# A change to a kernel

A Trainium2 kernel in Tile. Each change is traced through the code before it is run; then its result is given, and at the end why.

## The inputs

From the reference program:

~~~python
kernel_name = 'mk_recurrent_d2_jaxref_r4_4890a3'
~~~

The reference program's inputs, by name, type and shape:

~~~text
L0_attn_x: float32 [4, 1024, 512]
L0_attn_Wqkv: float32 [512, 1536]
L0_attn_bqkv: float32 [1536]
L0_attn_Wout: float32 [512, 512]
L0_attn_bout: float32 [512]
L0_attn_slopes: float32 [16]
L0_ffn_w_fc: float32 [2048, 512]
L0_ffn_w_proj: float32 [512, 2048]
L1_attn_wq: float32 [512, 512]
L1_attn_wk: float32 [512, 512]
L1_attn_wv: float32 [512, 512]
L1_attn_wo: float32 [512, 512]
L1_ffn_wq_gate: int32 [1408, 512]
L1_ffn_s_gate: float32 [1408]
L1_ffn_wq_up: int32 [1408, 512]
L1_ffn_s_up: float32 [1408]
L1_ffn_wq_down: int32 [512, 1408]
L1_ffn_s_down: float32 [512]
~~~

## The kernel

This version passes the check below. Parts that the changes do not touch are left out, as marked.

~~~python
# ... lines 1 to 4 stand in the diff
import concourse.tile as tile
from concourse import mybir
from concourse.masks import make_identity
# ... lines 8 to 13 stand in the diff
P = 128
B, N, D = 4, 1024, 512
NT = B * N
H, HD = 16, 32
KD = D // P
NTILE = NT // P
BLK = 512
TPB = BLK // P
NBLK = NT // BLK
FF0 = 2048
FF1 = 1408
NH1 = FF1 // P
QB = 128.0
QEPS = 1e-6
@with_exitstack
def kernel_body(ctx, tc, ins, out):
# ... lines 30 to 46 stand in the diff
    nc.vector.memset(ones, 1.0)
    eps5 = const.tile([P, 1], F32, tag="eps5", name="eps5")
# ... lines 49 to 54 stand in the diff
    def moments(pool, src, dst, name):
        n = src.shape[1] // 512
        bs = pool.tile([P, n, 6], F32, tag=f"bs{n}", name=f"bs_{name}")
        for c in range(n):
            nc.vector.bn_stats(bs[:, c, :], src[:, c * 512 : (c + 1) * 512])
        nc.vector.bn_aggr(dst, bs.rearrange("p c s -> p (c s)"))
    def inv_std(v, eps):
        nc.scalar.activation(v, v, AF.Sqrt, bias=eps)
        nc.vector.reciprocal(v, v)
    def transpose_to(dst, src, name, on_scalar):
        t = tr(f"tr_{name}")
        for k in range(4):
            nc.tensor.transpose(t[:, k, :], src[:, k * P : (k + 1) * P], ident)
        if on_scalar:
            nc.scalar.copy(dst, t)
        else:
            nc.vector.tensor_copy(dst, t)
    with ExitStack() as es:
        wp = es.enter_context(tc.tile_pool(name="a0w", bufs=1, reuse_waits="tile"))
        p2 = es.enter_context(tc.tile_pool(name="a0", bufs=2, reuse_waits="tile"))
        xt = {}
        def load_x(blk):
            for i in range(TPB):
                t = blk * TPB + i
                xt[t] = p2.tile([P, D], F32, tag="x", name=f"x0_{t}", bufs=6)
                nc.sync.dma_start(out=xt[t], in_=x_t[t])
        load_x(0)
        wqkv = []
        for k in range(KD):
            w = wp.tile([P, 3 * D], F32, tag=f"wqkv{k}", name=f"wqkv{k}")
            nc.sync.dma_start(out=w, in_=ins["Wqkv"][k * P : (k + 1) * P, :])
            wqkv.append(w)
        bqk = wp.tile([P, 8], F32, tag="bqk", name="bqk")
        nc.sync.dma_start(out=bqk, in_=ins["bqk"])
        vb = wp.tile([P, D], F32, tag="vb", name="vb")
        nc.sync.dma_start(out=vb, in_=ins["bv"].partition_broadcast(P))
        slb = wp.tile([P, H], F32, tag="slb", name="slb")
        nc.sync.dma_start(out=slb, in_=ins["slopes"].partition_broadcast(P))
        slp = wp.tile([P, 4], F32, tag="slp", name="slp")
        nc.sync.dma_start(out=slp, in_=ins["slopes_p"])
        bdmask = wp.tile([P, P], F32, tag="bdmask", name="bdmask")
        nc.sync.dma_start(out=bdmask, in_=ins["c_bdmask"])
        kj = wp.tile([P, 1], F32, tag="kj", name="kj")
        nc.sync.dma_start(out=kj, in_=ins["c_kj"])
        boutb = wp.tile([P, D], F32, tag="boutb", name="boutb")
        nc.sync.dma_start(out=boutb, in_=ins["bout"].partition_broadcast(P))
        wout = wp.tile([P, KD, D], F32, tag="wout", name="wout")
        nc.sync.dma_start(out=wout, in_=ins["Wout"].rearrange("(k p) n -> p k n", p=P))
        dec = wp.tile([P, H, P], F32, tag="dec", name="dec")
        qdec = wp.tile([P, 4, P], F32, tag="qdec", name="qdec")
        kdec = wp.tile([P, H], F32, tag="kdec", name="kdec")
        blkdec = wp.tile([P, 4], F32, tag="blkdec", name="blkdec")
        with tc.tile_pool(name="decw", bufs=1) as dp:
            cst = dp.tile([P, 3, P], F32, tag="cst", name="cst")
            nc.sync.dma_start(out=cst, in_=ins["c_decay"])
            nc.vector.tensor_scalar(slb, slb, -1.0, None, ALU.mult)
            nc.vector.tensor_scalar(slp, slp, -1.0, None, ALU.mult)
            for h in range(H):
                nc.scalar.activation(dec[:, h, :], cst[:, 0, :], AF.Exp, scale=slb[:, h : h + 1])
            nc.vector.tensor_tensor(
                dec, dec, cst[:, 1, None, :].to_broadcast([P, H, P]), ALU.mult
            )
            for g in range(4):
                nc.scalar.activation(qdec[:, g, :], cst[:, 2, :], AF.Exp, scale=slp[:, g : g + 1])
            nc.scalar.activation(kdec, slb, AF.Exp, scale=kj)
            nc.scalar.activation(blkdec, slp, AF.Exp, scale=float(P))
        state = [wp.tile([P, TPB + 1, P], F32, tag=f"st{g}", name=f"state{g}") for g in range(4)]
        def prep(blk):
            st = st0[blk]
            xnT = p2.tile([P, KD, BLK], F32, tag="xnT", name=f"xnT0_{blk}")
            for i in range(TPB):
                t = blk * TPB + i
                moments(p2, xt[t], st[:, i, 0:2], f"a{t}")
            inv_std(st[:, :, 1], eps5)
            for i in range(TPB):
                t = blk * TPB + i
                xn = p2.tile([P, D], F32, tag="xn", name=f"xn0_{t}")
                nc.vector.tensor_scalar(
                    xn, xt.pop(t), st[:, i, 0:1], st[:, i, 1:2], ALU.subtract, ALU.mult
                )
                moments(p2, xn, st[:, i, 2:4], f"b{t}")
                transpose_to(xnT[:, :, i * P : (i + 1) * P], xn, f"x0_{t}", True)
            inv_std(st[:, :, 3], eps6)
            return xnT
        def values(blk, xnT):
            v = p2.tile([P, TPB, D], F32, tag="v", name=f"v0_{blk}", bufs=1)
            for i in range(TPB):
                a = acc(f"v0ps_{blk}_{i}")
                for k in range(KD):
                    nc.tensor.matmul(
                        a, lhsT=xnT[:, k, i * P : (i + 1) * P], rhs=wqkv[k][:, 2 * D : 3 * D],
                        start=(k == 0), stop=(k == KD - 1),
                    )
                nc.vector.tensor_tensor(v[:, i, :], a, vb, ALU.add)
            return v
        def project(blk, g, xnT, v):
            nm = f"{blk}_{g}"
            qT = p2.tile([P, BLK], F32, tag="qT", name=f"qT0_{nm}")
            kT = p2.tile([P, BLK], F32, tag="kT", name=f"kT0_{nm}")
            for which, dst in ((1, kT), (0, qT)):
                a = acc(f"qk0_{nm}_{which}")
                c0 = which * D + g * P
                for k in range(KD):
                    nc.tensor.matmul(
                        a, lhsT=wqkv[k][:, c0 : c0 + P], rhs=xnT[:, k, :],
                        start=(k == 0), stop=(k == KD - 1),
                    )
                b0 = which * 4 + g
                nc.scalar.activation(dst, a, AF.Identity, bias=bqk[:, b0 : b0 + 1])
            qd = p2.tile([P, TPB, P], F32, tag="qd", name=f"qd0_{nm}")
            nc.gpsimd.tensor_tensor(
                qd, qT.rearrange("p (c i) -> p c i", i=P),
                qdec[:, g, None, :].to_broadcast([P, TPB, P]), ALU.mult,
            )
            kps = tr(f"k0t_{nm}")
            for i in range(TPB):
                nc.tensor.transpose(kps[:, i, :], kT[:, i * P : (i + 1) * P], ident)
            kd = p2.tile([P, TPB, P], F32, tag="kd", name=f"kd0_{nm}")
            nc.vector.tensor_tensor(
                kd.rearrange("p c (r d) -> p c r d", d=HD),
                kps.rearrange("p c (r d) -> p c r d", d=HD),
                kdec[:, None, 4 * g : 4 * g + 4, None].to_broadcast([P, TPB, 4, HD]),
                ALU.mult,
            )
            u = acc(f"u0_{nm}")
            for i in range(TPB):
# ... lines 181 to 186 left out
            if not fresh:
                nc.gpsimd.tensor_copy(s[:, 0, :], s[:, TPB, :])
            nc.vector.tensor_tensor(
                s[:, 1:, :], u.rearrange("p (c e) -> p c e", e=P),
                bdmask[:, None, :].to_broadcast([P, TPB, P]), ALU.mult,
            )
            for i in range(1 if fresh else 0, TPB):
                nc.vector.scalar_tensor_tensor(
                    s[:, i + 1, :], s[:, i, :], blkdec[:, g : g + 1], s[:, i + 1, :],
                    ALU.mult, ALU.add,
                )
            return qT, kT, qd
        def attend(blk, g, v, qT, kT, qd):
            nm = f"{blk}_{g}"
            fresh = blk % 2 == 0
            pts = []
            for pair in range(2):
                sc = big(f"sc0_{nm}_{pair}")
                for rr in range(2):
                    r0 = (2 * pair + rr) * HD
                    for i in range(TPB):
                        nc.tensor.matmul(
                            sc[:, rr, i * P : (i + 1) * P],
                            lhsT=kT[r0 : r0 + HD, i * P : (i + 1) * P],
                            rhs=qT[r0 : r0 + HD, i * P : (i + 1) * P],
                            start=True, stop=True,
                        )
                pt = p2.tile([P, 2, TPB, P], F32, tag="pt", name=f"pt0_{nm}_{pair}", bufs=3)
                h0 = 4 * g + 2 * pair
                for rr in range(2):
                    nc.vector.tensor_tensor(
                        pt[:, rr], sc[:, rr].rearrange("p (c i) -> p c i", i=P),
                        dec[:, h0 + rr, None, :].to_broadcast([P, TPB, P]), ALU.mult,
                    )
                pts.append(pt)
            o = acc(f"o0_{nm}")
            for i in range(TPB):
                cols = slice(i * P, (i + 1) * P)
                first = fresh and i == 0
                if not first:
                    nc.tensor.matmul(
                        o[:, cols], lhsT=state[g][:, i, :], rhs=qd[:, i, :], start=True, stop=False
                    )
                for r in range(4):
                    h = 4 * g + r
                    nc.tensor.matmul(
                        o[r * HD : (r + 1) * HD, cols],
                        lhsT=v[:, i, h * HD : (h + 1) * HD], rhs=pts[r // 2][:, r % 2, i, :],
                        start=first, stop=True,
                    )
            oT = p2.tile([P, BLK], F32, tag="oT", name=f"oT0_{nm}", bufs=5)
            nc.scalar.copy(oT, o)
            return oT
        def output(blk, oTs):
            for i in range(TPB):
                a = acc(f"wo0_{blk}_{i}")
# ... lines 243 to 247 left out
                nc.vector.tensor_tensor(xs[blk * TPB + i], a, boutb, ALU.add)
        xnT = prep(0)
        for blk in range(NBLK):
            if blk + 1 < NBLK:
                load_x(blk + 1)
            v = values(blk, xnT)
            nxt = project(blk, 0, xnT, v)
            oTs = []
            xnT_next = None
            for g in range(4):
                cur = nxt
                if g < 3:
                    nxt = project(blk, g + 1, xnT, v)
                elif blk + 1 < NBLK:
                    xnT_next = prep(blk + 1)
                oTs.append(attend(blk, g, v, *cur))
            output(blk, oTs)
            xnT = xnT_next
    with ExitStack() as es:
        wp = es.enter_context(tc.tile_pool(name="f0w", bufs=1, reuse_waits="tile"))
        p2 = es.enter_context(tc.tile_pool(name="f0", bufs=2, reuse_waits="tile"))
        nfc, npj = KD, FF0 // P
        wfc = [wp.tile([P, FF0], F32, tag=f"wfc{k}", name=f"wfc{k}") for k in range(nfc)]
        wpj = [wp.tile([P, 4, D], F32, tag=f"wpj{k}", name=f"wpj{k}") for k in range(npj // 4)]
# ... lines 272 to 278 left out
        def ternarize(tiles, name):
            part = wp.tile([P, 4], F32, tag=f"part_{name}", name=f"part_{name}")
            for k, w in enumerate(tiles):
                nc.vector.tensor_reduce(
                    part[:, k : k + 1], w, AX.X, ALU.add, apply_absolute_value=True
                )
            tot = acc(f"tot_{name}")
            nc.tensor.matmul(tot[:, :4], lhsT=ones, rhs=part, start=True, stop=True)
            gam = wp.tile([P, 4], F32, tag=f"gam_{name}", name=f"gam_{name}")
            nc.vector.tensor_reduce(gam[:, 0:1], tot[:, :4], AX.X, ALU.add)
            nc.vector.tensor_scalar(gam[:, 0:1], gam[:, 0:1], 1.0 / (FF0 * D), None, ALU.mult)
            nc.vector.tensor_scalar(gam[:, 1:2], gam[:, 0:1], QEPS, 0.5, ALU.add, ALU.mult)
            nc.vector.tensor_scalar(gam[:, 2:3], gam[:, 1:2], -1.0, None, ALU.mult)
            nc.vector.tensor_scalar(gam[:, 3:4], gam[:, 0:1], 1.0 / QB, None, ALU.mult)
            for k, w in enumerate(tiles):
                neg = p2.tile([P, FF0], F32, tag="h", name=f"neg_{name}_{k}", bufs=3)
                nc.vector.tensor_scalar(neg, w, gam[:, 2:3], None, ALU.is_lt)
                nc.vector.scalar_tensor_tensor(w, w, gam[:, 1:2], neg, ALU.is_gt, ALU.subtract)
            return gam[:, 3:4]
        def quantize(xv, gam):
            nc.vector.tensor_reduce(gam[:, 0:1], xv, AX.X, ALU.max, apply_absolute_value=True)
            nc.vector.reciprocal(gam[:, 1:2], gam[:, 0:1])
            nc.vector.tensor_scalar(xv, xv, gam[:, 1:2], QB, ALU.mult, ALU.mult)
            nc.vector.tensor_scalar(xv, xv, QB - QEPS, -QB + QEPS, ALU.min, ALU.max)
        x0 = {}
        def load_x0(t):
            x0[t] = p2.tile([P, D], F32, tag="x", name=f"x0f_{t}", bufs=3)
            nc.sync.dma_start(out=x0[t], in_=x_t[t])
        load_x0(0)
        g_fc = ternarize(wfc, "fc")
        g_pj = ternarize([w.rearrange("p c n -> p (c n)") for w in wpj], "pj")
        def norm_in(t):
            st = st0[t // TPB]
            i = t % TPB
            xq = p2.tile([P, D], F32, tag="xq", name=f"xq_{t}")
            nc.gpsimd.tensor_scalar(
                xq, x0[t], st[:, i, 0:1], st[:, i, 1:2], ALU.subtract, ALU.mult
            )
            nc.vector.tensor_scalar(xq, xq, st[:, i, 2:3], st[:, i, 3:4], ALU.subtract, ALU.mult)
            gam = p2.tile([P, 3], F32, tag="gam1", name=f"gam1_{t}", bufs=3)
            quantize(xq, gam)
            nc.vector.tensor_scalar(gam[:, 2:3], gam[:, 0:1], g_fc, None, ALU.mult)
            xqT = p2.tile([P, KD, P], F32, tag="xqT", name=f"xqT_{t}")
            transpose_to(xqT, xq, f"xq_{t}", True)
            return xqT, gam[:, 2:3]
        def fc(t, xqT, sc):
            h = p2.tile([P, FF0], F32, tag="h", name=f"h_{t}", bufs=3)
            for half in range(2):
                a = big(f"fc_{t}_{half}")
                for c in range(2):
                    c0 = (2 * half + c) * 512
                    for k in range(KD):
                        nc.tensor.matmul(
                            a[:, c, :], lhsT=xqT[:, k, :], rhs=wfc[k][:, c0 : c0 + 512],
                            start=(k == 0), stop=(k == KD - 1),
                        )
                nc.scalar.activation(
                    h[:, half * 1024 : (half + 1) * 1024], a.rearrange("p c n -> p (c n)"),
                    AF.Gelu, scale=sc,
                )
            mv = p2.tile([P, 2], F32, tag="mv", name=f"mv_{t}", bufs=3)
            moments(p2, h, mv, f"h{t}")
            inv_std(mv[:, 1:2], eps6)
            nc.vector.tensor_scalar(h, h, mv[:, 0:1], mv[:, 1:2], ALU.subtract, ALU.mult)
            gam = p2.tile([P, 3], F32, tag="gam2", name=f"gam2_{t}", bufs=3)
            quantize(h, gam)
            nc.vector.tensor_scalar(gam[:, 2:3], gam[:, 0:1], g_pj, 0.5, ALU.mult, ALU.mult)
            return h, gam[:, 2:3]
        def proj(t, h, hsc):
            def hT_of(q):
                hT = p2.tile([P, 4, P], F32, tag="hT", name=f"hT0_{t}_{q}", bufs=4)
                transpose_to(hT, h[:, q * 512 : (q + 1) * 512], f"h_{t}_{q}", q % 2 == 0)
                return hT
            d = acc(f"pj_{t}")
            hT = hT_of(0)
            for q in range(4):
                nxt = hT_of(q + 1) if q < 3 else None
                for c in range(4):
                    nc.tensor.matmul(
                        d, lhsT=hT[:, c, :], rhs=wpj[q][:, c, :],
                        start=(q == 0 and c == 0), stop=(q == 3 and c == 3),
                    )
                hT = nxt
            th = p2.tile([P, D], F32, tag="th", name=f"th0_{t}")
            nc.scalar.activation(th, d, AF.Tanh, scale=hsc)
# ... lines 364 to 369 stand in the diff
            if t + 1 < NTILE:
                load_x0(t + 1)
            hq = fc(t, *cur)
            if t + 1 < NTILE:
                cur = norm_in(t + 1)
            if pending is not None:
# ... lines 376 to 386 stand in the diff
            nc.sync.dma_start(out=W[n], in_=ins[n + "T"].rearrange("(k p) n -> p k n", p=P))
        rot = wp.tile([P, P], F32, tag="rot", name="rot")
# ... lines 389 to 469 stand in the diff
                        a, lhsT=yT[g, qh][:, c0 : c0 + P], rhs=W["wo"][:, g, :],
# ... lines 471 to 526 stand in the diff
        nc.sync.dma_start(out=sg, in_=ins["s_gate"])
        su = wp.tile([P, NH1], F32, tag="su", name="su")
        nc.sync.dma_start(out=su, in_=ins["s_up"])
        sdb = wp.tile([P, D], F32, tag="sdb", name="sdb")
        nc.sync.dma_start(out=sdb, in_=ins["s_down"].partition_broadcast(P))
        sg2 = wp.tile([P, NH1], F32, tag="sg2", name="sg2")
        nc.vector.tensor_scalar(sg2, sg, 0.5, None, ALU.mult)
        sgu = wp.tile([P, NH1], F32, tag="sgu", name="sgu")
        nc.vector.tensor_tensor(sgu, sg2, su, ALU.mult)
        wg, wu, wd = [], [], []
        for c in range(NH1):
            for n, lst in (("gate", wg), ("up", wu)):
                q = p2.tile([P, KD, P], I32, tag="wint", name=f"{n}_int{c}", bufs=4)
                nc.sync.dma_start(
                    out=q,
                    in_=ins[f"wq_{n}T"][:, c * P : (c + 1) * P].rearrange("(k p) n -> p k n", p=P),
                )
                w = wp.tile([P, KD, P], F32, tag=f"w{n}{c}", name=f"w{n}{c}")
                nc.vector.tensor_scalar(w, q, -128.0, None, ALU.add)
                lst.append(w)
        for c in range(NH1):
            q = p2.tile([P, D], I32, tag="wint", name=f"down_int{c}", bufs=4)
            nc.sync.dma_start(out=q, in_=ins["wq_downT"][c * P : (c + 1) * P, :])
# ... lines 550 to 563 stand in the diff
        def gated(blk, xnT):
            hs = []
            for c in range(NH1):
                gu = big(f"gu_{blk}_{c}")
                for n, w in enumerate((wg, wu)):
                    for k in range(KD):
                        nc.tensor.matmul(
                            gu[:, n, :], lhsT=w[c][:, k, :], rhs=xnT[:, k, :],
                            start=(k == 0), stop=(k == KD - 1),
                        )
                h = p2.tile([P, BLK], F32, tag="h", name=f"h1_{blk}_{c}", bufs=14)
                nc.scalar.activation(h, gu[:, 0, :], AF.Tanh, scale=sg2[:, c : c + 1])
                nc.vector.scalar_tensor_tensor(h, h, 1.0, gu[:, 0, :], ALU.add, ALU.mult)
                nc.vector.scalar_tensor_tensor(
                    h, h, sgu[:, c : c + 1], gu[:, 1, :], ALU.mult, ALU.mult
                )
                hs.append(h)
            return hs
        def down(blk, hs):
            for i in range(TPB):
                t = blk * TPB + i
                s = p2.tile([P, D], F32, tag="s", name=f"s1_{t}")
                nc.sync.dma_start(out=s, in_=s1_t[t])
                d = acc(f"dn_{t}")
                for c in range(NH1):
                    nc.tensor.matmul(
                        d, lhsT=hs[c][:, i * P : (i + 1) * P], rhs=wd[c],
                        start=(c == 0), stop=(c == NH1 - 1),
                    )
                th = p2.tile([P, D], F32, tag="th", name=f"th1_{t}")
# ... lines 594 to 600 stand in the diff
            hs = gated(blk, xnT)
            if blk + 1 < NBLK:
                xnT = prep2(blk + 1)
            down(blk, hs)
def _constants():
    f32 = np.float32
    j = np.arange(P)
    diff = j[None, :] - j[:, None]
    decay = np.stack([np.maximum(diff, 0), diff >= 0, np.broadcast_to(j, (P, P))], 1).astype(f32)
    bdmask = (j[:, None] // HD == j[None, :] // HD).astype(f32)
    kj = (P - j).astype(f32)[:, None]
    half, quarter = HD // 2, HD // 4
    rot = np.zeros((P, P), f32)
    inv = (f32(1.0) / f32(10000.0) ** (np.arange(0, HD, 2, dtype=f32) / f32(HD))).astype(f32)
    ang = np.arange(N, dtype=f32)[:, None] * inv[None, :]
    rope = np.zeros((P, 2, N), f32)
    for f in range(P):
        i = f % HD
        if i >= half:
            rope[f, 0] = 1.0
            continue
        low = i < quarter
        rot[f + quarter if low else f - quarter, f] = 1.0
        rope[f, 0] = np.cos(ang[:, i])
        rope[f, 1] = -np.sin(ang[:, i]) if low else np.sin(ang[:, i])
    return {"c_decay": decay, "c_bdmask": bdmask, "c_kj": kj, "c_rot": rot, "c_rope": rope}
def kernel(
    L0_attn_x, L0_attn_Wqkv, L0_attn_bqkv, L0_attn_Wout, L0_attn_bout, L0_attn_slopes,
    L0_ffn_w_fc, L0_ffn_w_proj, L1_attn_wq, L1_attn_wk, L1_attn_wv, L1_attn_wo,
    L1_ffn_wq_gate, L1_ffn_s_gate, L1_ffn_wq_up, L1_ffn_s_up, L1_ffn_wq_down, L1_ffn_s_down,
):
    import concourse.bacc as bacc
    from concourse.bass_utils import run_bass_kernel_spmd
    a = np.asarray
    bqkv = a(L0_attn_bqkv)
    given = {
        "x": a(L0_attn_x).reshape(NT, D),
        "Wqkv": a(L0_attn_Wqkv),
        "bqk": bqkv[: 2 * D].reshape(8, P).T,
        "bv": bqkv[2 * D :],
        "Wout": a(L0_attn_Wout),
        "bout": a(L0_attn_bout),
        "slopes": a(L0_attn_slopes),
        "slopes_p": np.repeat(a(L0_attn_slopes), HD).reshape(4, P).T,
        "w_fcT": a(L0_ffn_w_fc).T,
        "w_projT": a(L0_ffn_w_proj).T,
        "wqT": a(L1_attn_wq).T,
        "wkT": a(L1_attn_wk).T,
        "wvT": a(L1_attn_wv).T,
        "woT": a(L1_attn_wo).T,
        "wq_gateT": a(L1_ffn_wq_gate).T,
        "wq_upT": a(L1_ffn_wq_up).T,
        "wq_downT": a(L1_ffn_wq_down).T,
        "s_gate": a(L1_ffn_s_gate).reshape(NH1, P).T,
        "s_up": a(L1_ffn_s_up).reshape(NH1, P).T,
        "s_down": a(L1_ffn_s_down),
        **_constants(),
    }
    nc = bacc.Bacc("TRN2", target_bir_lowering=False, num_devices=1)
    arrays, ins = {}, {}
    for name, v in given.items():
        v = np.ascontiguousarray(v)
        arrays[f"in_{name}"] = v
        ins[name] = nc.dram_tensor(
            f"in_{name}", v.shape, mybir.dt.from_np(v.dtype), kind="ExternalInput"
        ).ap()
    out = nc.dram_tensor("out", (NT, D), F32, kind="ExternalOutput").ap()
    with tile.TileContext(nc) as tc:
        kernel_body(tc, ins, out)
    r = run_bass_kernel_spmd(nc, [arrays], core_ids=[0])
    return r.results[0]["out"].reshape(B, N, D)
~~~

## The check

Each version is built for the chip and then run in the instruction-level simulator with its race detector on. The run must end, and the outputs must be finite and agree with the reference within bounds. A version can fail by a data race, a semaphore race, a deadlock, NaN or inf, wrong values, a read of memory that it has not written, or a refusal by the build. The simulator fills memory that was never written with NaN and refuses most reads of bytes that still belong to an earlier tile. Tile gives a tile its slot at its first write; tiles of one tag take their slots in the order in which the code first writes them, while other ready work may be reordered; a deadlock over slots is found when the kernel is built.

## Change 1, to the kernel above

~~~diff
--- before.py
+++ after.py
@@ -1,4 +1,5 @@
 import math
+from collections import deque
 from contextlib import ExitStack
 import numpy as np
 import concourse.bass as bass
@@ -8,6 +9,7 @@
 from concourse._compat import with_exitstack
 F32 = mybir.dt.float32
 I32 = mybir.dt.int32
+BF16 = mybir.dt.bfloat16
 AF = mybir.ActivationFunctionType
 ALU = mybir.AluOpType
 AX = mybir.AxisListType
@@ -30,17 +32,18 @@
     nc = tc.nc
     PSUM = bass.MemoryType.PSUM
     const = ctx.enter_context(tc.tile_pool(name="const", bufs=1))
-    xs_pool = ctx.enter_context(tc.tile_pool(name="xs", bufs=1))
-    psum = ctx.enter_context(tc.tile_pool(name="psum", bufs=2, space=PSUM))
     dram = ctx.enter_context(tc.tile_pool(name="dram", bufs=1, space=bass.MemoryType.DRAM))
     x_t = ins["x"].rearrange("(t p) d -> t p d", p=P)
     out_t = out.rearrange("(t p) d -> t p d", p=P)
+    psum = None
     def big(name):
         return psum.tile([P, 2, 512], F32, tag="big", name=name)
     def acc(name):
         return psum.tile([P, 512], F32, tag="acc", name=name)
     def tr(name):
         return psum.tile([P, 4, P], F32, tag="tr", name=name)
+    x1 = dram.tile([NT, D], F32, tag="x1", name="x1")
+    x1_t = x1.rearrange("(t p) d -> t p d", p=P)
     ident = const.tile([P, P], F32, tag="ident", name="ident")
     make_identity(nc, ident)
     ones = const.tile([P, P], F32, tag="ones", name="ones")
@@ -49,6 +52,11 @@
     nc.vector.memset(eps5, 1e-5)
     eps6 = const.tile([P, 1], F32, tag="eps6", name="eps6")
     nc.vector.memset(eps6, 1e-6)
+    layer0 = ctx.enter_context(ExitStack())
+    psum = layer0.enter_context(
+        tc.tile_pool(name="psum0", bufs=2, space=PSUM, reuse_waits="tile")
+    )
+    xs_pool = layer0.enter_context(tc.tile_pool(name="xs", bufs=1, reuse_waits="tile"))
     xs = [xs_pool.tile([P, D], F32, tag=f"xs{t}", name=f"xs{t}") for t in range(NTILE)]
     st0 = [const.tile([P, TPB, 4], F32, tag=f"st0_{i}", name=f"st0_{i}") for i in range(NBLK)]
     st1 = [const.tile([P, TPB, 2], F32, tag=f"st1_{i}", name=f"st1_{i}") for i in range(NBLK)]
@@ -364,6 +372,7 @@
             nc.vector.scalar_tensor_tensor(th, th, 1.0, d, ALU.add, ALU.mult)
             nc.vector.scalar_tensor_tensor(xs[t], th, hsc, xs[t], ALU.mult, ALU.mult)
             nc.gpsimd.tensor_tensor(xs[t], xs[t], x0.pop(t), ALU.add)
+            nc.sync.dma_start(out=x1_t[t], in_=xs[t])
         cur = norm_in(0)
         pending = None
         for t in range(NTILE):
@@ -376,11 +385,17 @@
                 proj(t - 1, *pending)
             pending = hq
         proj(NTILE - 1, *pending)
+    layer0.close()
     s1 = dram.tile([NT, D], F32, tag="s1", name="s1")
     s1_t = s1.rearrange("(t p) d -> t p d", p=P)
     with ExitStack() as es:
+        pp = es.enter_context(
+            tc.tile_pool(name="psuma", bufs=1, space=PSUM, reuse_waits="tile")
+        )
         wp = es.enter_context(tc.tile_pool(name="a1w", bufs=1, reuse_waits="tile"))
         p2 = es.enter_context(tc.tile_pool(name="a1", bufs=2, reuse_waits="tile"))
+        def ring(name):
+            return pp.tile([P, 2, 512], F32, tag="ring", name=name, bufs=3)
         W = {}
         for n in ("wv", "wk", "wq", "wo"):
             W[n] = wp.tile([P, KD, D], F32, tag=n, name=n)
@@ -389,81 +404,91 @@
         nc.sync.dma_start(out=rot, in_=ins["c_rot"])
         cs = wp.tile([P, 2, N], F32, tag="cs", name="cs")
         nc.sync.dma_start(out=cs, in_=ins["c_rope"])
+        onesb = wp.tile([P, P], BF16, tag="onesb", name="onesb")
+        nc.vector.tensor_copy(onesb, ones)
+        identb = wp.tile([P, P], BF16, tag="identb", name="identb")
+        nc.vector.tensor_copy(identb, ident)
+        pieces = []
+        for i in range(2):
+            m3 = wp.tile([P, TPB, P], BF16, tag=f"m3_{i}", name=f"m3_{i}")
+            nc.vector.memset(m3, 0.0)
+            pieces.append(m3)
         TB = N // P
         QKS = 1.0 / math.sqrt(HD)
+        xnTs = {}
         def prep1(b):
             xnT = p2.tile([P, KD, N], F32, tag="xnT", name=f"xnT1_{b}", bufs=1)
+            xnTs[b] = xnT
             for half in range(2):
                 st = st1[2 * b + half]
+                xt = []
                 for i in range(TPB):
                     t = b * TB + half * TPB + i
-                    moments(p2, xs[t], st[:, i, :], f"c{t}")
+                    x = p2.tile([P, D], F32, tag="x", name=f"x1_{t}", bufs=5)
+                    nc.sync.dma_start(out=x, in_=x1_t[t])
+                    moments(p2, x, st[:, i, :], f"c{t}")
+                    xt.append(x)
                 inv_std(st[:, :, 1], eps5)
                 for i in range(TPB):
                     j = half * TPB + i
                     t = b * TB + j
                     xn = p2.tile([P, D], F32, tag="xn", name=f"xn1_{t}")
                     nc.vector.tensor_scalar(
-                        xn, xs[t], st[:, i, 0:1], st[:, i, 1:2], ALU.subtract, ALU.mult
-                    )
-                    transpose_to(xnT[:, :, j * P : (j + 1) * P], xn, f"x1_{t}", i % 2 == 0)
-            return xnT
-        def heads_in(b, g, xnT):
+                        xn, xt[i], st[:, i, 0:1], st[:, i, 1:2], ALU.subtract, ALU.mult
+                    )
+                    tp = ring(f"tr_x1_{t}")[:, 0, :].rearrange("p (k c) -> p k c", c=P)
+                    for k in range(KD):
+                        nc.tensor.transpose(tp[:, k, :], xn[:, k * P : (k + 1) * P], ident)
+                    dst = xnT[:, :, j * P : (j + 1) * P]
+                    if i % 2 == 0:
+                        nc.scalar.copy(dst, tp)
+                    else:
+                        nc.vector.tensor_copy(dst, tp)
+                    yield
+        heads = {}
+        def heads_in(b, g):
             nm = f"{b}_{g}"
+            xnT = xnTs[b]
             v = p2.tile([P, TB, P], F32, tag="v", name=f"v1_{nm}")
+            kT = p2.tile([P, N], F32, tag="wkT", name=f"wkT1_{nm}")
+            qT = p2.tile([P, N], F32, tag="wqT", name=f"wqT1_{nm}")
+            heads[b, g] = v, kT, qT
+            for n, dst in (("wk", kT), ("wq", qT)):
+                for half in range(2):
+                    cols = slice(half * 512, (half + 1) * 512)
+                    a = ring(f"{n}1_{nm}_{half}")
+                    for k in range(KD):
+                        nc.tensor.matmul(
+                            a[:, 0, :], lhsT=W[n][:, k, g * P : (g + 1) * P], rhs=xnT[:, k, cols],
+                            start=(k == 0), stop=(k == KD - 1),
+                        )
+                    raw = p2.tile([P, 512], F32, tag="raw", name=f"raw_{n}_{nm}_{half}")
+                    nc.scalar.copy(raw, a[:, 0, :])
+                    yield
+                    ro = a[:, 1, :]
+                    nc.tensor.matmul(ro, lhsT=rot, rhs=raw, start=True, stop=True)
+                    nc.vector.tensor_tensor(dst[:, cols], ro, cs[:, 1, cols], ALU.mult)
+                    nc.vector.tensor_tensor(raw, raw, cs[:, 0, cols], ALU.mult)
+                    nc.vector.tensor_tensor(dst[:, cols], dst[:, cols], raw, ALU.add)
+            yield
             for half in range(2):
-                a = acc(f"v1ps_{nm}_{half}")
+                a = ring(f"v1ps_{nm}_{half}")
                 for i in range(TPB):
                     t0 = (half * TPB + i) * P
                     for k in range(KD):
                         nc.tensor.matmul(
-                            a[:, i * P : (i + 1) * P], lhsT=xnT[:, k, t0 : t0 + P],
+                            a[:, 0, i * P : (i + 1) * P], lhsT=xnT[:, k, t0 : t0 + P],
                             rhs=W["wv"][:, k, g * P : (g + 1) * P],
                             start=(k == 0), stop=(k == KD - 1),
                         )
                 nc.vector.tensor_copy(
-                    v[:, half * TPB : (half + 1) * TPB, :], a.rearrange("p (c e) -> p c e", e=P)
-                )
-            outs = []
-            for n in ("wk", "wq"):
-                dst = p2.tile([P, N], F32, tag=n + "T", name=f"{n}T1_{nm}")
-                for half in range(2):
-                    cols = slice(half * 512, (half + 1) * 512)
-                    a = acc(f"{n}1_{nm}_{half}")
-                    for k in range(KD):
-                        nc.tensor.matmul(
-                            a, lhsT=W[n][:, k, g * P : (g + 1) * P], rhs=xnT[:, k, cols],
-                            start=(k == 0), stop=(k == KD - 1),
-                        )
-                    raw = p2.tile([P, 512], F32, tag="raw", name=f"raw_{n}_{nm}_{half}")
-                    nc.scalar.copy(raw, a)
-                    ro = tr(f"rot_{n}_{nm}_{half}").rearrange("p a b -> p (a b)")
-                    nc.tensor.matmul(ro, lhsT=rot, rhs=raw, start=True, stop=True)
-                    nc.vector.tensor_tensor(dst[:, cols], ro, cs[:, 1, cols], ALU.mult)
-                    nc.gpsimd.tensor_tensor(raw, raw, cs[:, 0, cols], ALU.mult)
-                    nc.gpsimd.tensor_tensor(dst[:, cols], dst[:, cols], raw, ALU.add)
-                outs.append(dst)
-            return v, outs[0], outs[1]
-        def scores(nm, r, qt, kT, qT):
-            r0 = r * HD
-            sc = big(f"sc1_{nm}")
-            for n in range(2):
-                nc.tensor.matmul(
-                    sc[:, n, :], lhsT=qT[r0 : r0 + HD, qt * P : (qt + 1) * P],
-                    rhs=kT[r0 : r0 + HD, n * 512 : (n + 1) * 512], start=True, stop=True,
-                )
-            scf = sc.rearrange("p a b -> p (a b)")
-            m = p2.tile([P, 4], F32, tag="m", name=f"m_{nm}", bufs=4)
-            nc.vector.tensor_reduce(m[:, 0:1], scf, AX.X, ALU.max)
-            nc.vector.tensor_scalar(m[:, 1:2], m[:, 0:1], -QKS, None, ALU.mult)
-            p = p2.tile([P, N], F32, tag="p", name=f"p_{nm}")
-            nc.scalar.activation(p, scf, AF.Exp, bias=m[:, 1:2], scale=QKS, accum_out=m[:, 2:3])
-            nc.vector.reciprocal(m[:, 3:4], m[:, 2:3])
-            nc.vector.tensor_scalar(p, p, m[:, 3:4], None, ALU.mult)
-            return p
+                    v[:, half * TPB : (half + 1) * TPB, :],
+                    a[:, 0, :].rearrange("p (c e) -> p c e", e=P),
+                )
+                yield
         def wo_out(b, yT):
             for i in range(TB):
-                a = acc(f"wo1_{b}_{i}")
+                a = ring(f"wo1_{b}_{i}")[:, 0, :]
                 qh, c0 = i // 4, (i % 4) * P
                 for g in range(4):
                     nc.tensor.matmul(
@@ -471,56 +496,161 @@
                         start=(g == 0), stop=(g == 3),
                     )
                 so = p2.tile([P, D], F32, tag="so", name=f"so_{b}_{i}")
-                nc.vector.tensor_copy(so, a)
+                nc.scalar.copy(so, a)
                 nc.sync.dma_start(out=s1_t[b * TB + i], in_=so)
-        for b in range(B):
-            xnT = prep1(b)
-            nxt = heads_in(b, 0, xnT)
-            yT = {}
-            for g in range(4):
-                v, kT, qT = nxt
-                units = [(qh, r, qt) for qh in range(2) for r in range(4) for qt in range(4)]
-                queue = []
-                hold = {}
-                def finish(unit, p):
-                    qh, r, qt = unit
-                    nm = f"{b}_{g}_{qh}_{r}_{qt}"
-                    if qt % 2 == 0:
-                        hold["pT"] = p2.tile([P, TB, 2 * P], F32, tag="pT", name=f"pT_{nm}")
-                    pT = hold["pT"]
-                    c0 = (qt % 2) * P
-                    for half in range(2):
-                        transpose_to(
-                            pT[:, half * 4 : half * 4 + 4, c0 : c0 + P],
-                            p[:, half * 512 : (half + 1) * 512], f"p_{nm}_{half}", half == 0,
-                        )
-                    if qt % 2 == 0:
-                        return
-                    if r == 0 and qt == 1:
-                        hold["y"] = acc(f"y_{nm}")
-                    y = hold["y"]
-                    q0 = (qt // 2) * 2 * P
-                    for kb in range(TB):
-                        nc.tensor.matmul(
-                            y[r * HD : (r + 1) * HD, q0 : q0 + 2 * P],
-                            lhsT=v[:, kb, r * HD : (r + 1) * HD], rhs=pT[:, kb, :],
-                            start=(kb == 0), stop=(kb == TB - 1),
-                        )
-                    if r == 3 and qt == 3:
-                        yT[g, qh] = p2.tile([P, 512], F32, tag=f"yT{g}{qh}", name=f"yT_{nm}", bufs=1)
-                        nc.scalar.copy(yT[g, qh], y)
-                for n, unit in enumerate(units):
-                    qh, r, qt = unit
-                    p = scores(f"{b}_{g}_{qh}_{r}_{qt}", r, qh * 4 + qt, kT, qT)
-                    queue.append((unit, p))
-                    if len(queue) > 1:
-                        finish(*queue.pop(0))
-                    if n == 16 and g < 3:
-                        nxt = heads_in(b, g + 1, xnT)
-                while queue:
-                    finish(*queue.pop(0))
-            wo_out(b, yT)
+                yield
+        filler = deque()
+        def fill(n):
+            while n and filler:
+                if next(filler[0], filler) is filler:
+                    filler.popleft()
+                else:
+                    n -= 1
+        def finish(gen):
+            while gen in filler:
+                fill(1)
+        def top(u, j, hp, mx):
+            b, g, qh = u
+            _, kT, qT = heads[b, g]
+            qt, n = j // 2, j % 2
+            sc = ring(f"sq_{b}_{g}_{qh}_{j}_{hp}")
+            q0 = qh * 512 + qt * P
+            for hh in range(2):
+                r = slice((2 * hp + hh) * HD, (2 * hp + hh + 1) * HD)
+                nc.tensor.matmul(
+                    sc[:, hh, :], lhsT=qT[r, q0 : q0 + P], rhs=kT[r, n * 512 : (n + 1) * 512],
+                    start=True, stop=True,
+                )
+            nc.vector.tensor_reduce(mx[:, qt, 2 * hp : 2 * hp + 2, n], sc, AX.X, ALU.max)
+        def split(s, u, mx):
+            nm = p2.tile([P, TPB, 4], F32, tag="nm", name=f"nm_{s}")
+            nc.vector.tensor_reduce(nm, mx, AX.X, ALU.max, negate=True)
+            m3 = pieces[s % 2].rearrange("p q (h c) -> p q h c", c=HD)
+            nc.vector.tensor_copy(m3[:, :, :, 0], nm)
+            nc.vector.tensor_tensor(nm, nm, m3[:, :, :, 0], ALU.subtract)
+            nc.vector.tensor_copy(m3[:, :, :, 1], nm)
+            nc.vector.tensor_tensor(nm, nm, m3[:, :, :, 1], ALU.subtract)
+            nc.vector.tensor_copy(m3[:, :, :, 2], nm)
+        def turn(s):
+            tp = pp.tile([P, TPB, P], BF16, tag="ring", name=f"tr_m_{s}", bufs=3)
+            for i in range(TPB):
+                nc.tensor.transpose(tp[:, i, :], pieces[s % 2][:, i, :], identb)
+            mT = p2.tile([P, TPB * P], BF16, tag="mT", name=f"mT_{s}")
+            nc.scalar.copy(mT, tp.rearrange("p q c -> p (q c)"))
+            return mT
+        def expo(u, kb, hp, mT, pT):
+            b, g, qh = u
+            _, kT, qT = heads[b, g]
+            sc = ring(f"sk_{b}_{g}_{qh}_{kb}_{hp}")
+            rows = [(2 * hp + hh) * HD for hh in range(2)]
+            for hh, r0 in enumerate(rows):
+                nc.tensor.matmul(
+                    sc[:, hh, :], lhsT=kT[r0 : r0 + HD, kb * P : (kb + 1) * P],
+                    rhs=qT[r0 : r0 + HD, qh * 512 : (qh + 1) * 512], start=True, stop=False,
+                )
+            for hh, r0 in enumerate(rows):
+                nc.tensor.matmul(
+                    sc[:, hh, :], lhsT=onesb[r0 : r0 + 3, :], rhs=mT[r0 : r0 + 3, :],
+                    start=False, stop=True,
+                )
+            nc.scalar.activation(pT[:, 2 * hp : 2 * hp + 2, :], sc, AF.Exp, scale=QKS)
+        def values1(u, kb, pT, y):
+            v = heads[u[0], u[1]][0]
+            for h in range(4):
+                r = slice(h * HD, (h + 1) * HD)
+                nc.tensor.matmul(
+                    y[r, :], lhsT=v[:, kb, r], rhs=pT[:, h, :],
+                    start=(kb == 0), stop=(kb == TB - 1),
+                )
+        def sums(z, parts):
+            for n, part in enumerate(parts):
+                for h in range(4):
+                    nc.tensor.matmul(
+                        z[h * HD : (h + 1) * HD, :], lhsT=ones[:, :HD], rhs=part[:, h, :],
+                        start=(n == 0), stop=(n == len(parts) - 1),
+                    )
+        units = [(b, g, qh) for b in range(B) for g in range(4) for qh in range(2)]
+        yTs = {b: {} for b in range(B)}
+        filler.append(prep1(0))
+        filler.append(heads_in(0, 0))
+        fill(1000)
+        mT = None
+        late = None
+        fed = None
+        for s in range(len(units) + 1):
+            new = units[s] if s < len(units) else None
+            old = units[s - 1] if s else None
+            if new and new[2] == 0:
+                if fed is not None:
+                    finish(fed)
+                n = s // 2 + 1
+                if n < 4 * B:
+                    b, g = divmod(n, 4)
+                    if g == 0:
+                        filler.append(prep1(b))
+                    fed = heads_in(b, g)
+                    filler.append(fed)
+            mx = p2.tile([P, TPB, 4, 2], F32, tag="mx", name=f"mx_{s}") if new else None
+            y = pp.tile([P, 512], F32, tag="y", name=f"y_{s}") if old else None
+            held, parts = None, []
+            for j in range(TB + 1):
+                if j < TB:
+                    pT = None
+                    if old:
+                        pT = p2.tile([P, 4, 512], F32, tag="pT", name=f"pT_{s}_{j}", bufs=4)
+                    for hp in range(2):
+                        if new:
+                            top(new, j, hp, mx)
+                        if old:
+                            expo(old, j, 1 - hp, mT, pT)
+                if old and j:
+                    values1(old, j - 1, held, y)
+                if j == TB and new:
+                    split(s, new, mx)
+                if old and j < TB:
+                    if j % 4 == 1:
+                        part = p2.tile([P, 4, 512], F32, tag="part", name=f"part_{s}_{j}", bufs=3)
+                        nc.gpsimd.tensor_tensor(part, held, pT, ALU.add)
+                        parts.append(part)
+                    elif j % 4:
+                        nc.gpsimd.tensor_tensor(parts[-1], parts[-1], pT, ALU.add)
+                    held = pT
+                if late and j == 3:
+                    u, yr, ps = late
+                    z = pp.tile([P, 512], F32, tag="z", name=f"z_{s}")
+                    sums(z, ps)
+                    rz = p2.tile([P, 512], F32, tag="rz", name=f"rz_{s}")
+                    nc.vector.reciprocal(rz, z)
+                    b, g, qh = u
+                    yT = p2.tile([P, 512], F32, tag=f"yT{g}{qh}", name=f"yT_{b}_{g}_{qh}", bufs=1)
+                    nc.vector.tensor_tensor(yT, yr, rz, ALU.mult)
+                    yTs[b][g, qh] = yT
+                    if g == 3 and qh == 1:
+                        filler.appendleft(wo_out(b, yTs[b]))
+                    late = None
+                if j in (0, 2, 4, 5, 7, 8):
+                    fill(2)
+            if old:
+                yr = p2.tile([P, 512], F32, tag="yr", name=f"yr_{s}")
+                nc.scalar.copy(yr, y)
+                late = old, yr, parts
+            if new:
+                mT = turn(s)
+        u, yr, ps = late
+        z = pp.tile([P, 512], F32, tag="z", name="z_last")
+        sums(z, ps)
+        rz = p2.tile([P, 512], F32, tag="rz", name="rz_last")
+        nc.vector.reciprocal(rz, z)
+        b, g, qh = u
+        yT = p2.tile([P, 512], F32, tag=f"yT{g}{qh}", name=f"yT_{b}_{g}_{qh}", bufs=1)
+        nc.vector.tensor_tensor(yT, yr, rz, ALU.mult)
+        yTs[b][g, qh] = yT
+        filler.append(wo_out(b, yTs[b]))
+        fill(1000)
     with ExitStack() as es:
+        psum = es.enter_context(
+            tc.tile_pool(name="psum1", bufs=2, space=PSUM, reuse_waits="tile")
+        )
         wp = es.enter_context(tc.tile_pool(name="f1w", bufs=1, reuse_waits="tile"))
         p2 = es.enter_context(tc.tile_pool(name="f1", bufs=2, reuse_waits="tile"))
         sg = wp.tile([P, NH1], F32, tag="sg", name="sg")
@@ -550,14 +680,19 @@
             w = wp.tile([P, D], F32, tag=f"wd{c}", name=f"wd{c}")
             nc.vector.scalar_tensor_tensor(w, q, -128.0, sdb, ALU.add, ALU.mult)
             wd.append(w)
+        x2 = {}
         def prep2(blk):
             st = st1[blk]
+            for i in range(TPB):
+                t = blk * TPB + i
+                x2[t] = p2.tile([P, D], F32, tag="x", name=f"x2_{t}", bufs=8)
+                nc.sync.dma_start(out=x2[t], in_=x1_t[t])
             xnT = p2.tile([P, KD, BLK], F32, tag="xnT", name=f"xnT2_{blk}")
             for i in range(TPB):
                 t = blk * TPB + i
                 xn = p2.tile([P, D], F32, tag="xn", name=f"xn2_{t}")
                 nc.gpsimd.tensor_scalar(
-                    xn, xs[t], st[:, i, 0:1], st[:, i, 1:2], ALU.subtract, ALU.mult
+                    xn, x2[t], st[:, i, 0:1], st[:, i, 1:2], ALU.subtract, ALU.mult
                 )
                 transpose_to(xnT[:, :, i * P : (i + 1) * P], xn, f"x2_{t}", True)
             return xnT
@@ -594,7 +729,7 @@
                 nc.scalar.activation(th, d, AF.Tanh, scale=0.5)
                 nc.vector.scalar_tensor_tensor(th, th, 1.0, d, ALU.add, ALU.mult)
                 nc.vector.scalar_tensor_tensor(th, th, 0.5, s, ALU.mult, ALU.mult)
-                nc.gpsimd.tensor_tensor(th, th, xs[t], ALU.add)
+                nc.gpsimd.tensor_tensor(th, th, x2.pop(t), ALU.add)
                 nc.sync.dma_start(out=out_t[t], in_=th)
         xnT = prep2(0)
         for blk in range(NBLK):
~~~

### Trace

1. Hunks in order.
 - Imports: `deque`, `BF16`.
 - Head: the pools `xs` and `psum0` move into `layer0`; `psum` is rebound later; a DRAM tile `x1` is added.
 - Layer 0 FFN: `nc.sync.dma_start(out=x1_t[t], in_=xs[t])` is added, then `layer0.close()`.
 - Layer 1 attention: PSUM pool `psuma` with tags `ring` (3 bufs), `y`, `z`; new `onesb`, `identb`, `pieces`; `prep1`, `heads_in` and `wo_out` become generators fed from `filler`; softmax becomes `top`, `split`, `turn`, `expo`, `values1`, `sums`.
 - Layer 1 FFN: PSUM pool `psum1`; `x2` tiles (8 bufs) are loaded from `x1`.

2. PSUM space. `psum0` holds big 2×2 banks, acc 2, tr 2: 8 banks. `psuma` holds `ring` 3×2 = 6, `y` 1, `z` 1: 8 banks. `psum1` is again 8. `layer0.close()` precedes `psuma`, and each later pool sits in its own `with`. `big`, `acc` and `tr` read `psum` from the enclosing function, where every rebinding occurs. Eight banks at a time fit.

3. SBUF space in layer 1 attention, KiB per partition. `a1w`: W 32, rot 0.5, cs 8, onesb and identb 0.5, m3 2, about 43. `a1`: xnT 16, x 10, xn 4, v 8, wkT 8, wqT 8, raw 4, so 4, mT 2, pT 32, part 24, rz 4, yT 16, yr 4, about 144 plus small tiles. With `const` the total is near 190, well under the usable 208.

4. Does `x1` reach its readers? Each row tile is stored after the last write of `xs[t]`, the gpsimd add, and read back by `nc.sync.dma_start(out=x, in_=x1_t[t])`. Both go through the tracked DRAM tile, so the DMA read waits for the DMA write. In the FFN, `prep2(blk + 1)` runs before `down(blk)`: 4 + 4 = 8 live `x` tiles against `bufs=8`.

5. Softmax shift. `mx[:, qt, 2 * hp : 2 * hp + 2, n]` is filled for j = 0..7 (qt = j//2, n = j%2) and both hp, so every element is written before `split`. `m3` is zeroed, then columns 32h+0..2 hold three bf16 pieces of the negated maximum. The bf16 transpose writes bf16 into PSUM, which the Trainium skill's PSUM page allows: transposes write the input dtype uncast. `mT[r0 : r0 + 3, :]` with `onesb` adds the three pieces to each score. The same shift enters numerator and sum, so its rounding cancels.

6. Accumulation bits in `expo`. `sc[:, 0, :]` and `sc[:, 1, :]` are two banks. Each gets one `start=True` matmul and one `start=False` matmul from the same row group, so no second `start` clears a live group, and no two row tiles share a bank. In `values1` and `sums` the four heads write four different quadrants of one bank, which are independent zero regions.

7. `parts`: j=1 creates a part from pT0 and pT1, j=2 and 3 add, j=5 creates the second, j=6 and 7 add. Two parts live on as `late`; the next s takes the third slot at j=1 and releases the old two after `sums` at j=3, before its second part at j=5. This tag does not block.

8. Generators. `fill` pops an exhausted generator and moves on; `finish(fed)` loops until the head generator leaves the deque, so `heads[b, g]` is fully traced before its first reader. `prep1(b)` stands before `heads_in(b, 0)`, so `xnTs[b]` exists.

9. Lifetimes of head tiles. `kT` (tag `wkT`), `qT` (tag `wqT`) and `v` take the pool default of two slots. Number the heads k = 4b+g. Units s = 2k and 2k+1 are head k. At s=0, n = s//2+1 = 1 feeds head 1; its seven yields end within the twelve fills of s=0. At s=2: `new` = (0,1,0) is head 1, `old` = (0,0,1) is head 0, and n=2 appends `heads_in(0, 2)`. Three heads are therefore in use during s=2 with two slots per tag. Question: can head 2 simply wait for head 0's slot?

10. Head 0's `kT` and `qT` are released after their last accessors. `expo(old, j, 1 - hp, mT, pT)` reads them up to j=7 of s=2. Head 2 starts at j=0 of s=2, since `filler` is otherwise empty and `if j in (0, 2, 4, 5, 7, 8): fill(2)` runs there.
 - j=0, first call: ring tile a0, `raw0` copied, yield.
 - j=0, second call: `ro = a[:, 1, :]` into a0, then `nc.vector.tensor_tensor(dst[:, cols], ro, ...)` is the first write of head 2's `kT`. It must wait for head 0's slot, so a0 stays held. Then a1 and `raw1`.
 - j=2, third call: a1's `ro` likewise waits on `dst`; a2 gets the `wq` projection.

11. Can a2 be released? `nc.scalar.copy(raw, a[:, 0, :])` for a2 needs a third `raw` tile, with two slots. `raw0` is released only after `nc.vector.tensor_tensor(dst[:, cols], dst[:, cols], raw, ALU.add)`, which needs the unwritten `kT`. So a2's copy waits, and head 2's `qT` would wait on head 0 as well. a0, a1 and a2 now own all three `ring` slots.

12. Could the scheduler let `expo` pass? The score tiles of j=1 and j=2 stand before a2 and run through the one remaining slot. The tiles after a2, first a3 from the fourth call and then the `sq`/`sk` tiles of j=3, share tag `ring`, whose first writes follow code order. None can get a slot. So `expo` for j=3..7 never runs, head 0's `kT` is never released, `dst` is never written, and a0 is never released. Reordering of other ready work does not help, because every `expo` needs a `ring` slot.

13. Remaining places. `xnT` has one slot, but `prep1(1)` is appended after `finish` has completed head 3, its last reader. `yT` has one slot per (g, qh); `wo_out` goes to the front of the deque and is drained by the following fills, long before the next batch rewrites it. Neither alters the cycle of step 12.

14. Weighing. Spaces, the operands of steps 5 and 6, DRAM ordering and values close. The slot cycle at s=2 does not depend on a schedule: three live heads against two slots, with the third head's blocked steps absorbing three `ring` buffers needed by the first head's last readers. It should be found when the build schedules the kernel, before any simulation. Forecast: deadlock.

Verdict before the run: it deadlocks (chance of passing: 8 in 100).

### Result

The version deadlocked.

~~~text
DeadlockException: Deadlock detected!
Tile xn1_10_9000 (needed by I-9001, InstTensorScalarPtr from kernel.py::436) is waiting for a slot of tag 'xn' of pool 'a1' (bufs=2); all of that tag's slots are held by xn1_8_8931, xn1_9_8939.
Tile x1_15_9095 (needed by I-9096, InstDMACopy from kernel.py::428) is waiting for a slot of tag 'x' of pool 'a1' (bufs=5); all of that tag's slots are held by x1_10_8919, x1_11_8924, x1_12_9080, x1_13_9085, x1_14_9090.
Tile wkT1_0_2_7787 (needed by I-7797, InstTensorTensor from kernel.py::470) is waiting for a slot of tag 'wkT' of pool 'a1' (bufs=2); all of that tag's slots are held by wkT1_0_0_7293, wkT1_0_1_7385.
Tile wq1_0_2_1_7875 (needed by I-7876, InstMatmult from kernel.py::461) is waiting for a slot of tag 'ring' of pool 'psuma' (bufs=3); all of that tag's slots are held by wk1_0_2_0_7789, wk1_0_2_1_7800, wq1_0_2_0_7864.
Tile raw_wq_0_2_0_7869 (needed by I-7870, InstTensorCopy from kernel.py::466) is waiting for a slot of tag 'raw' of pool 'a1' (bufs=2); all of that tag's slots are held by raw_wk_0_2_0_7794, raw_wk_0_2_1_7805.
If the tiles on a line above must be live at the same time, raise bufs= for their tag or give some of them another tag.
  line 803, in kernel: with tile.TileContext(nc) as tc:
~~~

## Trying a fix

Steps 9 to 12 found this fault. The `wkT` line matches step 9: heads 0_0 and 0_1 hold both slots that head 0_2 needs. `ring` held by `wk1_0_2_0`, `wk1_0_2_1`, `wq1_0_2_0`, and `raw` full, match steps 10 to 12. The `xn` and `x` lines queue behind `ring`.

~~~diff
--- before.py
+++ after.py
@@ -450,7 +450,7 @@
             nm = f"{b}_{g}"
             xnT = xnTs[b]
-            v = p2.tile([P, TB, P], F32, tag="v", name=f"v1_{nm}")
-            kT = p2.tile([P, N], F32, tag="wkT", name=f"wkT1_{nm}")
-            qT = p2.tile([P, N], F32, tag="wqT", name=f"wqT1_{nm}")
+            v = p2.tile([P, TB, P], F32, tag="v", name=f"v1_{nm}", bufs=3)
+            kT = p2.tile([P, N], F32, tag="wkT", name=f"wkT1_{nm}", bufs=3)
+            qT = p2.tile([P, N], F32, tag="wqT", name=f"wqT1_{nm}", bufs=3)
             heads[b, g] = v, kT, qT
             for n, dst in (("wk", kT), ("wq", qT)):
~~~

With three slots per tag, head k+2 writes beside heads k and k+1. Head k+3 starts two units later, when all reads of head k stand earlier in the code, so no `ring` or `raw` tile waits on a later `expo`. `v` gets the same room, since its copies would hold two `ring` tiles. The cost is 12 KiB per partition, about 201 of 208. The remaining risk is a race or wrong value that the deadlock hid. Chance of passing: 84 in 100.

The patched version passed the check.

The run confirms that the build finds a slot for every tile and that the outputs agree; the patched version was not run on a chip. The patch cures the fault and gives up no overlap, only 12 KiB per partition. No run tested the third `v` slot alone, so its need is not proven: with two, the `v` copies would hold two `ring` tiles until `values1` ends, and the third could still serve `expo`.

## Why change 1 failed

Tile gives a slot at first write, in code order within a tag, so a prefetch that waits for a slot also keeps every buffer it has already filled whose last accessor must wait for that slot, and later tiles of that shared tag cannot pass the one that waits. In the earlier kernel `nxt = heads_in(b, g + 1, xnT)` was written while only head g was being read, so two slots sufficed.

On a chip. The build stops while the instructions are being ordered, so no program exists and nothing reaches a chip.

The trace in hindsight. Steps 9 to 12 decided it, and they hold: the message names the holders that they predict. The result settles step 9's question whether head 2 can simply wait: it cannot. The values of steps 4 to 6 went untested in the failing version, which never got past the build; the patched version then ran through them and passed. No deciding step rested on left-out lines.

To carry over. When a change prefetches one stage further ahead, count the stages live at once against each tag's slots, and check whether the blocked prefetch holds buffers of a shared ring that the oldest stage still needs to finish.
